# A change to a kernel

A Trainium2 kernel in raw Bass. Each change is traced through the code before it is run; then its result is given, and at the end why.

## The inputs

From the reference program:

~~~python
kernel_name = 'mk_cond_resid_d1_seqx_r2_9e0c90'
_drawn_inputs = setup_inputs
def setup_inputs(seed: int=0):
    np.random.seed(seed)
    _w = jnp.asarray
    def _rec_inputs():
        import jax
        import jax.numpy as jnp
        _rk = jax.random.key(seed)
        x = -0.0003929 + 0.9999 * jax.random.normal(jax.random.fold_in(_rk, 1), (2, 2048, 512), jnp.float32)
        _lenS = 2048 - jax.random.randint(jax.random.fold_in(_rk, 7), (2,), 0, max(1, 2048 // 4) + 1, jnp.int32)
        _lenS2 = 2048 - jax.random.randint(jax.random.fold_in(_rk, 8), (2,), 0, max(1, 2048 // 4) + 1, jnp.int32)
        cond_2048 = 0.00782532 + 1.00527 * jax.random.normal(jax.random.fold_in(_rk, 11), (2, 1024), jnp.float32)
        return (x, cond_2048)
    x, cond_2048 = _rec_inputs()
    def _L0_cond_setup():
        import jax, jax.numpy as jnp
        import numpy as np
        B, S, D_MODEL, D_INNER, D_STATE = (4, 2048, 512, 1024, 16)
        key = jax.random.key(seed)
        ks = jax.random.split(key, 12)
        inp = {'x': jax.random.normal(ks[0], (B, S, D_MODEL), jnp.float32), 't_emb': jax.random.normal(ks[1], (B, D_INNER), jnp.float32), 'W_in': jax.random.normal(ks[2], (2 * D_INNER, D_MODEL), jnp.float32) * 0.02, 'W_conv': jax.random.normal(ks[3], (D_INNER, 1, 4), jnp.float32) * 0.1, 'b_conv': jnp.zeros((D_INNER,), jnp.float32), 'ln_g': jnp.ones((D_INNER,), jnp.float32), 'ln_b': jnp.zeros((D_INNER,), jnp.float32), 'W_xproj': jax.random.normal(ks[4], (3 * D_STATE, D_INNER), jnp.float32) * 0.02, 'W_dt': jax.random.normal(ks[5], (D_STATE, D_STATE), jnp.float32) * 0.01, 'b_dt': jax.random.uniform(ks[6], (D_STATE,), jnp.float32) * 0.1, 'A_log': jax.random.normal(ks[7], (D_STATE,), jnp.float32) * 0.1, 'D': jnp.ones((D_INNER,), jnp.float32) * 0.1, 'W_out': jax.random.normal(ks[8], (D_MODEL, D_INNER), jnp.float32) * 0.02}
        return inp
    _L0_cond_all = _L0_cond_setup()
    _L0_cond_in = {k: v for k, v in _L0_cond_all.items() if k in ('W_in', 'W_conv', 'b_conv', 'ln_g', 'ln_b', 'W_xproj', 'W_dt', 'b_dt', 'A_log', 'D', 'W_out')}
    del _L0_cond_all
    return {'x': x, 'cond_2048': cond_2048, 'L0_cond_W_in': _L0_cond_in['W_in'], 'L0_cond_W_conv': _L0_cond_in['W_conv'], 'L0_cond_b_conv': _L0_cond_in['b_conv'], 'L0_cond_ln_g': _L0_cond_in['ln_g'], 'L0_cond_ln_b': _L0_cond_in['ln_b'], 'L0_cond_W_xproj': _L0_cond_in['W_xproj'], 'L0_cond_W_dt': _L0_cond_in['W_dt'], 'L0_cond_b_dt': _L0_cond_in['b_dt'], 'L0_cond_A_log': _L0_cond_in['A_log'], 'L0_cond_D': _L0_cond_in['D'], 'L0_cond_W_out': _L0_cond_in['W_out']}
def setup_inputs(seed=0):
    import zlib
    import numpy as np
    out = dict(_drawn_inputs(seed))
    spreads = {'L0_cond_b_conv': (0.0, 0.1),
     'L0_cond_ln_g': (1.0, 0.2),
     'L0_cond_ln_b': (0.0, 0.1),
     'L0_cond_D': (0.10000000149011612, 0.6)}
    factors = {'L0_cond_W_dt': 8.0, 'L0_cond_b_dt': 8.0, 'L0_cond_A_log': 8.0}
    for name, (base, spread) in spreads.items():
        noise = np.random.default_rng([zlib.crc32(name.encode()), seed]).standard_normal(out[name].shape)
        drawn = base * np.exp(spread * noise) if base else spread * noise
        out[name] = jnp.asarray(drawn.astype(out[name].dtype))
    for name, factor in factors.items():
        out[name] = (out[name] * factor).astype(out[name].dtype)
    return out
~~~

## The kernel

This version passes the check below. Parts that the changes do not touch are left out, as marked.

~~~python
import numpy as np
import concourse.bass as bass
from concourse import mybir
from contextlib import ExitStack
BATCH, SEQ, DM, DI, NS, TAPS = 2, 2048, 512, 1024, 16, 4
P = 128
DB = DI // P
CB = DM // P
STEPS = BATCH * SEQ // P
SUB = 32
NSUB = P // SUB
NQ = 4
QN = NS // NQ
WAYS = P // NS
TILES = DB * NQ
BANK = 512
CLIP = 10.0
# ... lines 18 to 21 left out
def row_steps():
    return np.arange(P).reshape(WAYS, NS).T.reshape(-1)
def shape_constants():
    s = np.arange(P)
    t = np.arange(P)
    step = row_steps()
    tri = ((s[:, None] <= step[None, :]) & (s[:, None] >= 1)).astype(np.float32)
    shuffle = (t[:, None] == step[None, :]).astype(np.float32)
# ... lines 30 to 64 stand in the diff
        def sb(name, shape, dt=F):
            return S.enter_context(nc.sbuf_tensor(name, shape, dt))
# ... lines 67 to 82 stand in the diff
        row_b = sb("row_b", [P, DI])
        row_d = sb("row_d", [P, DI])
        gw = sb("gw", [P, DB, 3 * NS])
        sums = sb("sums", [P, 2, 3 * NS])
        conv_b = sb("conv_b", [P, BATCH, DB])
# ... lines 88 to 93 left out
        xr = sb("xr", [P, BATCH, DB, TAPS - 1 + P])
        conv = sb("conv", [P, DB, P])
        xcT = sb("xcT", [P, DB, P])
# ... lines 97 to 102 left out
        xn = sb("xn", [P, 2, DI])
        xh = sb("xh", [P, DI], H)
        xl = sb("xl", [P, DI], H)
        st = sb("st", [P, 2, 6])
        mom = sb("mom", [P, 2])
        tiny = sb("tiny", [P, 8])
        z = sb("z", [P, 3 * NS])
        z1 = sb("z1", [P, 3 * NS])
        z2 = sb("z2", [P, 3 * NS])
# ... lines 112 to 132 stand in the diff
        ts = sb("ts", [P, 2, NSUB, 2, NS * SUB], H)
        upper = sb("upper", [P, RING, BANK])
        ks = sb("ks", [P, 2, NS, P])
        kend = sb("kend", [P, 2, DB, NS])
        kT = sb("kT", [P, 2, 4, 4, P])
# ... lines 138 to 144 stand in the diff
        ps_flip = S.enter_context(nc.psum_tensor("ps_flip", [P, 2, BANK], F))
        ps_job = S.enter_context(nc.psum_tensor("ps_job", [P, 2, BANK], F))
        def since(eng, name, value):
            if isinstance(value, int) and value <= 0:
# ... lines 149 to 163 stand in the diff
        def exists(k, off):
            return not isinstance(k, int) or 0 <= k + off < STEPS
        def bank_free(pe, k, m):
            kk, mm = k, m
            while True:
                mm -= 2
                if mm < 0:
# ... lines 171 to 190 left out
        for g in range(2):
            part = slice(g * DB // 2, (g + 1) * DB // 2)
            pieces.append((w_out_dram[:, g], w_out[:, 0, part], w_out[:, 1, part]))
        def staged_like(n, piece):
            flat = staged[n % 2]
            return flat if len(piece.shape) == 2 else flat.rearrange("p (c d) -> p c d", d=piece.shape[2])
# ... lines 197 to 203 stand in the diff
            for p in range(2):
                carry = A["carry"].rearrange("r (j c) -> r j c", j=NSUB)
                loads.append((ts[96:128, p].rearrange("r j v c -> r j (v c)"), carry))
                for r in (0, 32):
                    loads.append((xs[r:r + 1, p], A["ones16"].rearrange("o (j d) -> o j d", j=NSUB)))
            for dst, src in loads:
                sp.dma_start(dst, src).then_inc(sem["const_in"], 16)
            for n, (src, _, _) in enumerate(pieces):
                since(sp, "w_high", n - 1)
                since(sp, "w_low", n - 1)
                sp.dma_start(staged_like(n, src), src).then_inc(sem[f"w_piece{n % 2}"], 16)
# ... lines 215 to 217 left out
            def body(k, p):
# ... lines 219 to 222 left out
                if exists(k, 2):
# ... lines 224 to 229 left out
                    sp.dma_start(xf[:], xT_dram[b, :, :, bass.ds(c * P, P)]).then_inc(sem["xT_in"], 16)
                if exists(k, -1):
                    b, c = chunk(-1)
                    if not (isinstance(k, int) and k < 2):
                        sp.wait_ge(sem[f"out_done{p}"], 16 * ((k - p) // 2))
                    sp.dma_start(res[:], x_dram[b, bass.ds(c * P, P), :]).then_inc(sem["res_in"], 16)
                if exists(k, 1):
# ... lines 237 to 242 stand in the diff
                        sp.dma_start(xs[1:SUB, pn, jj], xh[a + 1:a + SUB]).then_inc(xstack, 16)
                        sp.dma_start(xs[SUB + 1:2 * SUB, pn, jj], xh[a + 1:a + SUB]).then_inc(xstack, 16)
                    sp.wait_ge(sem["xl_done"], j + 1)
# ... lines 246 to 251 stand in the diff
                        sp.wait_ge(sem["xT_low"], k + 3)
                    else:
                        sp.wait_ge(sem["xs_low"], k + 1)
                        sp.wait_ge(sem["xs_high"], k + 1)
                    sp.dma_start(xf[:], xTs_dram[b, :, :, bass.ds(c * P, P)]).then_inc(sem["xs_in"], 16)
                if exists(k, -1):
                    b, c = chunk(-1)
# ... lines 259 to 265 stand in the diff
                                         bnd16[:, h, v].rearrange("n (j t) -> n j t", j=NSUB)
                                         ).then_inc(sem["bound_out"], 16)
                    sp.wait_ge(sem["bound_out"], 64 * (j + 1))
                    for h in range(2):
# ... lines 270 to 275 stand in the diff
                        for r, half in ((0, tth), (SUB, ttl), (2 * SUB, tth)):
                            lead = 0 if r == 2 * SUB else 1
                            rows = half[a + lead:a + SUB].rearrange("s (o n) t -> s o (n t)", o=1)
# ... lines 279 to 294 stand in the diff
        @block.tensor
        def _(pe):
            mm = nc.tensor.matmul
            tr = nc.tensor.transpose
            pe.wait_ge(sem["const_in"], N_CONST)
            pe.wait_ge(sem["prep"], 1)
            for i, row in enumerate((row_g, row_b, row_d)):
# ... lines 302 to 308 left out
            for i, src in enumerate((gw, bw)):
                for c in range(DB):
                    last = mm(ps_up[:, i, 0:3 * NS], ones, src[:, c], start=(c == 0), stop=(c == DB - 1))
# ... lines 312 to 317 left out
            def job(k, p, m, part):
                _, parts, name, i, off, per = JOBS[m]
# ... lines 320 to 323 left out
                ps = ps_job[:, m % 2]
                ready = sem[name + "_ready"]
                half = slice(i * BANK, (i + 1) * BANK)
# ... lines 327 to 331 left out
                if name == "xr":
                    for e in share(4):
                        d = (4 * i + e) * P
                        for c in range(CB):
                            for n, (a, b) in enumerate(PASSES):
                                last = mm(ps[:, e * P:(e + 1) * P], w_in[:, a, c, d:d + P], x16[:, b, c, :],
                                          start=(c == n == 0), stop=(c == CB - 1 and n == 2))
                elif name == "gate":
                    for c in share(CB):
                        for n, (a, b) in enumerate(PASSES):
                            last = mm(ps, x16[:, a, c, :], w_in[:, b, c, DI + i * BANK:DI + (i + 1) * BANK],
                                      start=(c == n == 0), stop=(c == CB - 1 and n == 2))
                elif name == "xt":
                    for e in range(4):
                        last = tr(ps[:, e * P:(e + 1) * P], xcT[:, 4 * i + e, :], ident)
                elif name == "z":
                    for c in range(DB):
                        last = mm(ps[:, 0:3 * NS], xcT[:, c, :], gw[:, c, :], start=(c == 0), stop=(c == DB - 1))
                elif name == "zT":
                    for e in range(3):
                        last = tr(ps[0:NS, e * P:(e + 1) * P], z[:, e * NS:(e + 1) * NS], ident)
                elif name == "dt":
                    last = mm(ps[0:3 * NS, 0:P], small[:, 0:3 * NS], zT[:, 2, :], start=True, stop=True)
                elif name == "mb":
# ... lines 356 to 381 stand in the diff
                                      start=False, stop=(e == 3))
                elif name == "yT":
                    for e in range(4):
                        d = 4 * i + e
                        last = tr(ps[:, e * P:(e + 1) * P], y[:, d * P:(d + 1) * P], ident)
                elif name == "out":
                    for c in share(DB):
                        for n, (a, b) in enumerate(PASSES):
                            last = mm(ps, yT[:, a, c, :], w_out[:, b, c, :], start=(c == n == 0),
                                      stop=(c == DB - 1 and n == 2))
                if part == parts - 1:
                    last.then_inc(ready, 1)
            def inputs(j, q, name, i):
# ... lines 395 to 400 left out
                elif name == "xt":
                    pe.wait_ge(sem["silu_done"], 2 * j + i + 1)
                elif name == "z":
                    pe.wait_ge(sem["silu_done"], 2 * (j + 1))
                elif name == "zT":
                    pe.wait_ge(sem["zb"], j + 1)
                elif name == "dt":
# ... lines 408 to 419 stand in the diff
                    pe.wait_ge(sem["flip_copied"], TILES * j + NQ * (i + 1))
                    if i == 0:
                        pe.wait_ge(sem["cr_taken"], j + 1)
                    if i % 4 == 0:
                        pe.wait_ge(sem["dx_done"], 2 * j + i // 4 + 1)
                elif name == "yT":
                    pe.wait_ge(sem["y_gated"], 2 * j + i + 1)
                elif name == "out":
                    pe.wait_ge(sem["yT_taken"], 2 * (j + 1))
            def fill(k, p, s):
                g = TILES * k + s
                u, q = divmod(s, NQ)
                if s == 0:
# ... lines 433 to 438 stand in the diff
                    o = ps[:, s % 2].rearrange("d (n t) -> d n t", n=QN)
                    for jj in range(NSUB):
                        last = mm(o[:, :, SUB * jj:SUB * (jj + 1)], xs[:, p, jj, u * P:(u + 1) * P],
                                  ts[:, p, jj, v, q * QN * SUB:(q + 1) * QN * SUB].rearrange("s (n t) -> s n t", n=QN),
                                  start=True, stop=True)
                    last.then_inc(sem[ready], 1)
            def flip(k, p, s):
# ... lines 446 to 451 left out
                for e in range(4):
                    last = tr(ps_flip[:, s % 2, e * P:(e + 1) * P], flat[:, bass.ds(4 * q + e, P, step=NS)], ident)
# ... lines 454 to 473 left out
        def _(act):
            copy, act_fn = nc.scalar.copy, nc.scalar.activation
# ... lines 476 to 478 left out
            for i, row in enumerate((row_g, row_b, row_d)):
                for h in range(2):
# ... lines 481 to 484 left out
                    copy(row[:, h * BANK:(h + 1) * BANK], ps_job[:, n % 2]).then_inc(sem["rowbc_taken"], 1)
            act.wait_ge(sem["sums_ready"], 2)
            copy(sums[:], ps_up[:, :, 0:3 * NS]).then_inc(sem["sums_taken"], 1)
            for n, (_, high, _) in enumerate(pieces):
                act.wait_ge(sem[f"w_piece{n % 2}"], 16 * (n // 2 + 1))
                act_fn(high, staged_like(n, high), ACT.Identity, scale=WS).then_inc(sem["w_high"], 1)
            def bank(name, i=0):
                return ps_job[:, BANK_OF[name, i]]
            def side(k, p, point):
                def take(name, i, off, per):
# ... lines 495 to 511 stand in the diff
                    take("yT", i, -1, 2)
                    since(act, "z_ready", min(k + 2, STEPS) if isinstance(k, int) else k + 2)
                    copy(yT[:, 0, 4 * i:4 * i + 4, :],
                         bank("yT", i).rearrange("d (e t) -> d e t", e=4)).then_inc(sem["yT_high"], 1)
                for i in at("gate", 0):
                    take("gate", i, 0, 2)
                    since(act, "y_gated", 2 * (k - 1) + i + 1)
                    act_fn(gate[:, i * BANK:(i + 1) * BANK], bank("gate", i), ACT.Silu, scale=1 / WS
                           ).then_inc(sem["gate_taken"], 1)
                if point == 23 and exists(k, 1):
                    j, q = k + 1, (p + 1) % 2
                    act.wait_ge(sem["xn_done"], j + 1)
                    since(act, "carry_taken", 2 * j)
                    act_fn(ch[:], xn[:, q], ACT.Square, accum_out=tiny[:, 4:5]).then_inc(sem["squares"], 1)
                    act.wait_ge(sem["squares"], j + 1)
                    act_fn(xh[:], xn[:, q], ACT.Identity).then_inc(sem["xh_done"], 1)
                if point == 25 and exists(k, 2):
                    act.wait_ge(sem["xT_in"], 16 * (k + 3))
                    since(act, "gate_ready", 2 * (k + 1))
                    if isinstance(k, int) and k == -1:
                        act.wait_ge(sem["xr_ready"], 2)
# ... lines 533 to 544 stand in the diff
                    act_fn(xr[:, p, 4 * i:4 * i + 4, TAPS - 1:], bank("xr", i).rearrange("d (e t) -> d e t", e=4),
                           ACT.Identity, scale=1 / WS).then_inc(sem["xr_taken"], 1)
                if point == 46 and exists(k, 1):
                    act.wait_ge(sem["xs_in"], 16 * (k + 2))
                    since(act, "xr_ready", min(2 * (k + 3), 2 * STEPS) if isinstance(k, int) else 2 * (k + 3))
                    since(act, "gate_ready", 2 * (k + 1))
                    copy(x16[:, 0], xf[:]).then_inc(sem["xs_high"], 1)
                if point in (49, 57) and exists(k, 2):
                    i = (point - 49) // 8
                    part = slice(4 * i, 4 * i + 4)
# ... lines 555 to 560 stand in the diff
                    since(act, "xa", k + 2)
                    copy(xc[:, i * BANK:(i + 1) * BANK], bank("xt", i)).then_inc(sem["xt_taken"], 1)
                for i in at("carry", 1):
                    take("carry", i, 1, 2)
                    act.wait_ge(sem[f"xstack_in{1 - p}"], N_XSTACK * pair(k, p, 1))
                    copy(ch[:, i * BANK:(i + 1) * BANK], bank("carry", i)).then_inc(sem["carry16"], 1)
# ... lines 567 to 593 left out
        def _(dve):
            tt, tsc, stt = nc.vector.tensor_tensor, nc.vector.tensor_scalar, nc.vector.scalar_tensor_tensor
            nc.vector.memset(ones, 1.0)
            nc.vector.memset(zeros[:], 0.0)
# ... lines 598 to 605 stand in the diff
            tap0 = 3
            tt(ws[:, 0, :], cols[:, :, tap0], cols[:, :, tap0 + 1], ALU.add).then_inc(sem["p16"], 1)
            tt(ws[:, 1, :], cols[:, :, tap0 + 2], cols[:, :, tap0 + 3], ALU.add).then_inc(sem["p16"], 1)
            dve.wait_ge(sem["p16"], 2)
            tt(ws[:, 2, :], ws[:, 0, :], ws[:, 1, :], ALU.add).then_inc(sem["p16"], 1)
            dve.wait_ge(sem["p16"], 3)
            for b in range(BATCH):
                cond = cols[:, :, 3 + TAPS + b]
                tt(ws[:, 3 + b, :], ws[:, 2, :], cond, ALU.mult).then_inc(sem["p16"], 1)
# ... lines 615 to 625 left out
            def bank(name, i=0):
                return ps_job[:, BANK_OF[name, i]]
            def side(k, p, point):
                j, q = k + 1, (p + 1) % 2
                if point == 0 and exists(k, 1):
# ... lines 631 to 639 left out
                    tsc(tiny[:, 2:3], mom[:, 0:1], -1.0, None, ALU.mult).then_inc(sem["norm_in"], 1)
# ... lines 641 to 645 left out
                if point == 7 and exists(k, 1):
                    dve.wait_ge(sem["rstd"], j + 1)
                    tsc(tiny[:, 3:4], tiny[:, 2:3], tiny[:, 1:2], None, ALU.mult).then_inc(sem["moments"], 1)
                    dve.wait_ge(sem["z_taken"], j + 1)
                    stt(z2[:], z1[:], tiny[:, 1:2], sums[:, 1, :], ALU.mult, ALU.add).then_inc(sem["z1"], 1)
                if point == 25 and exists(k, 1):
# ... lines 652 to 658 stand in the diff
                    dve.wait_ge(sem["dt_taken"], j + 1)
                    since(dve, "weighted", j)
                    tsc(ad[:], th[:], a01[:, 1:2], 1.0, ALU.mult, ALU.add).then_inc(sem["ad"], 1)
                    dve.wait_ge(sem["ad"], j + 1)
                    nc.vector.tensor_tensor_scan(pf[:, 1, 1:], ad[:, 1:], zeros[:, 1:], 1.0,
# ... lines 664 to 717 stand in the diff
                    dve.wait_ge(sem["cr_ready"], k + 1)
                    since(dve, "y_ready", DB * k)
                    rep = bank("cr")[:, 0:P].rearrange("r (g e i) -> r g e i", g=4, e=4)
                    d = delta.rearrange("r (o i) -> r o i", o=1).broadcast_to([P, 4, WAYS])
                    for e in range(4):
                        last = tt(cst[:, :, e, WAYS * e:WAYS * (e + 1)], rep[:, :, e], d, ALU.mult)
                    last.then_inc(sem["cr_taken"], 1)
                for i in range(2):
# ... lines 726 to 728 left out
                    stt(yT[:, 1, 4 * i:4 * i + 4, :], bank("yT", i).rearrange("d (e t) -> d e t", e=4), 1.0,
                        yT[:, 0, 4 * i:4 * i + 4, :], ALU.mult, ALU.subtract).then_inc(sem["yT_taken"], 1)
                if point == LAST["out", 0] and exists(k, -1):
                    dve.wait_ge(sem["out_ready"], k)
# ... lines 733 to 735 left out
                dve.wait_ge(sem["y_ready"], DB * k + u + 1)
# ... lines 737 to 772 left out
        def _(pool):
            tt, tsc = nc.gpsimd.tensor_tensor, nc.gpsimd.tensor_scalar
            pool.wait_ge(sem["const_in"], N_CONST)
            pool.wait_ge(sem["halo_set"], 2)
            pool.wait_ge(sem["prep"], 1)
            pool.wait_ge(sem["rowbc_taken"], 6)
            def body(k, p):
                j, q = k + 1, (p + 1) % 2
                for s in range(TILES):
# ... lines 782 to 789 left out
                        tt(xn[:, q], xn[:, q], row_b[:], ALU.add).then_inc(sem["xn_done"], 1)
                    if s == 6 and exists(k, -1):
                        gated(k - 1, 1 - p, 1)
                    if s == 10 and exists(k, 1):
                        pool.wait_ge(sem["squares"], j + 1)
                        tt(tiny[:, 5:6], tiny[:, 4:5], halfs[:, 1:2], ALU.pow).then_inc(sem["root"], 1)
                        pool.wait_ge(sem["root"], j + 1)
                        carrier(p, 2 * TAPS)
                        tsc(tiny[:, 6:7], tiny[:, 5:6], 1.0, 0.0, ALU.min, ALU.max).then_inc(sem["nrm"], 1)
                        pool.wait_ge(sem["xh_done"], j + 1)
                        since(pool, f"stack_in{1 - q}", N_STACK * pair(k, p, 0))
                        tt(xl[:], xn[:, q], xh[:], ALU.subtract).then_inc(sem["xl_done"], 1)
                    if s == 13 and exists(k, 2):
                        pool.wait_ge(sem["xT_high"], k + 3)
                        tt(x16[:, 1], xf[:], x16[:, 0], ALU.subtract).then_inc(sem["xT_low"], 1)
# ... lines 805 to 817 stand in the diff
                            tt(dst[:], src[:].rearrange("s (n o) -> s n o", o=1).broadcast_to([P, NS, SUB]), m,
                               ALU.mult).then_inc(sem["tt_done"], 1)
                    if 19 <= s < 27 and exists(k, 2):
                        convolve(k, p, *divmod(s - 19, TAPS))
                    if s == 24 and exists(k, 0):
                        gated(k, p, 0)
            def convolve(k, p, i, tap):
# ... lines 825 to 830 stand in the diff
                    since(pool, "xa", min(k + 2, STEPS) if isinstance(k, int) else k + 2)
                dst = tapped if tap else conv[:]
                if tap >= 2:
                    pool.wait_ge(sem["tap"], 3 * n + tap - 1)
                carrier(p, TAPS * i + tap)
                for d in range(4 * i, 4 * i + 4):
                    off = conv_b[:, p, d:d + 1] if tap == 0 else 0.0
                    last = tsc(dst[:, d, :], xr[:, p, d, tap:tap + P], cols[:, d, 3 + tap:4 + tap], off,
                               ALU.mult, ALU.add)
                last.then_inc(sem["tap_made"], 1)
# ... lines 841 to 848 left out
            def gated(k, p, i):
                pool.wait_ge(sem["y_taken"], DB * k + 4 * (i + 1))
                pool.wait_ge(sem["gate_taken"], 2 * k + i + 1)
                half = slice(i * BANK, (i + 1) * BANK)
# ... lines 853 to 855 left out
def kernel(x, cond_2048, L0_cond_W_in, L0_cond_W_conv, L0_cond_b_conv, L0_cond_ln_g, L0_cond_ln_b,
# ... lines 857 to 879 left out
    ins, aps = {}, {}
    for name, a in arrays.items():
        a = np.ascontiguousarray(a)
        ins[f"in_{name}"] = a
# ... lines 884 to 890 stand in the diff
~~~

## The check

Each version is built for the chip and then run in the instruction-level simulator with its race detector on. The run must end, and the outputs must be finite and agree with the reference within bounds. A version can fail by a data race, a semaphore race, a deadlock, NaN or inf, wrong values, a read of memory that it has not written, or a refusal by the build. The simulator fills memory that was never written with NaN and refuses most reads of bytes that still belong to an earlier tile.

## Change 1, to the kernel above

~~~diff
--- before.py
+++ after.py
@@ -30,35 +30,33 @@
     r = np.arange(SUB)
     sub = ((r[:, None] <= r[None, :]) & (r[:, None] >= 1)).astype(np.float32)
     sub = np.tile(sub, (NSUB, 1))
-    heads = np.array([SUB * jj for jj in range(NSUB)] + [P - 1])
+    heads = np.array([P - 1] + [SUB * jj for jj in range(1, NSUB)])
     prefix = ((s[:, None] <= heads[None, :]) & (s[:, None] >= 1)).astype(np.float32)
     delta = np.tile(np.eye(WAYS, dtype=np.float32), (NS, 1))
     low = np.where((s % SUB) >= NS, -1.0, 0.0).astype(np.float32)[:, None]
     c128 = np.concatenate([np.eye(P, dtype=np.float32), tri, shuffle, sub, prefix, delta, low], axis=1)
-    twice = np.tile(np.eye(NS, dtype=np.float32), (1, P // NS))
-    twice[:, SUB:] = 0.0
     spread = np.repeat(np.eye(NS, dtype=np.float32), WAYS, axis=1)
-    c16 = np.concatenate([twice, spread], axis=1)
     carry = np.zeros((2, NS, NSUB, 2, NS, SUB), np.float16)
     for n in range(NS):
-        carry[:, n, 1:, :, n, :] = -1.0
+        carry[:, n, 1:, :, n, :] = 1.0
         carry[:, n, 0, :, n, 0] = 1.0
     ones = np.ones((1, NSUB * DI), np.float16)
-    return {"c128": c128, "c16": c16, "carry": carry.reshape(2 * NS, -1), "ones16": ones}
+    return {"c128": c128, "spread": spread, "carry": carry.reshape(2 * NS, -1), "ones16": ones}
 SEMS = """
 xT_in xs_in xT_high xT_low xs_high xs_low w_piece0 w_piece1 w_high w_low res_in out_done0 out_done1 const_in
 xstack_in0 xstack_in1 stack_in0 stack_in1 bound_out bound_in0 bound_in1
 rows_ready ones_ready gw_ready sums_ready sums_taken halo_set prep rowbc_ready rowbc_taken p16 act_prep
 lower_ready upper_ready upper_copied scanned flipped flip_copied
 xr_ready xr_taken xt_ready xt_taken z_ready z_taken zT_ready zT_taken dt_ready dt_taken
-mb_ready mb_taken cr_ready cr_taken hin_ready hin_taken carry_ready carry_taken
+mb_ready mb_taken cr_ready cr_taken carry_ready carry_taken
 hend_ready hend_taken y_ready y_taken yT_ready yT_taken gate_ready gate_taken
 out_ready out_taken
 conv_done tap tap_made silu_done stats aggr rstd moments z1 zb ad scan_p recip weighted bound16 bound_all
 norm_in xa xg xn_done xh_done xl_done yT_high squares root nrm nb16 tt_done dx_done kend_done y_gated h1_done
 carry16
+row_out row_in h1_in0 h1_in1 h_scaled decay0 h1_high h1_low h1_raw
 """.split()
-def build(nc, A, out, scratch):
+def build(nc, A, out, scratch, row_dram):
     F, H = mybir.dt.float32, mybir.dt.float16
     ALU, ACT = mybir.AluOpType, mybir.ActivationFunctionType
     with ExitStack() as S:
@@ -67,16 +65,14 @@
         sem = {n: S.enter_context(nc.semaphore(n)) for n in SEMS}
         w_in = sb("w_in", [P, 2, CB, 2 * DI], H)
         w_out = sb("w_out", [P, 2, DB, DM], H)
-        c128 = sb("c128_sb", [P, 3 * P + SUB + NSUB + 1 + WAYS + 1])
+        c128 = sb("c128_sb", [P, 3 * P + SUB + NSUB + WAYS + 1])
         at = 0
         parts = []
-        for width in (P, P, P, SUB, NSUB + 1, WAYS, 1):
+        for width in (P, P, P, SUB, NSUB, WAYS, 1):
             parts.append(c128[:, at:at + width])
             at += width
         ident, tri, shuffle, submask, prefix, delta, neg_low = parts
-        c16 = sb("c16_sb", [NS, 2 * P])
-        twice = c16[:, 0:P]
-        spread = c16[:, P:2 * P]
+        spread = sb("spread_sb", [NS, P])
         cols = sb("cols_sb", [P, DB, 3 + TAPS + BATCH])
         small = sb("small_sb", [NS, 3 * NS + 2])
         row_g = sb("row_g", [P, DI])
@@ -112,21 +108,22 @@
         zT = sb("zT", [NS, 3, P])
         th = sb("th", [NS, P])
         ad = sb("ad", [NS, P])
-        a0 = sb("a0", [NS, 2])
+        first_decay = sb("first_decay", [NS, 1])
         pf = sb("pf", [NS, 2, P])
         p_end = sb("p_end", [NS, 2])
         bc = sb("bc", [NS, 2, 2, P])
-        bnd = sb("bnd", [NS, 2, P])
         bnd16 = sb("bnd16", [NS, 2, 2, P], H)
         mT = sb("mT", [P, 2, P])
         nbh = sb("nbh", [P, NS], H)
         nbl = sb("nbl", [P, NS], H)
-        bq = sb("bq", [P, NS])
-        bqm = sb("bqm", [P, 2, NSUB + 1, 2, NS])
+        bqm = sb("bqm", [P, 2, NSUB, 2, NS], H)
         cst = sb("cst", [P, 4, 4, SUB])
         tth = sb("tth", [P, NS, SUB], H)
         ttl = sb("ttl", [P, NS, SUB], H)
-        h1 = sb("h1", [NS, 2, DI])
+        h1 = sb("h1", [NS, DI])
+        lend = sb("lend", [NS, 2, DI])
+        xn0 = conv[0:NS].rearrange("n c t -> n (c t)")
+        h16 = xcT[0:NS].rearrange("n c t -> n (c t)").bitcast(H).rearrange("n (h d) -> n h d", h=2)
         ch = xh
         cc = xl
         xs = sb("xs", [P, 2, NSUB, DI], H)
@@ -138,7 +135,7 @@
         gate = sb("gate", [P, DI])
         y = sb("y", [P, DI])
         ones = y[:, 0:P]
-        dx = sb("dx", [P, DI])
+        dx = sb("dx", [P, BANK])
         res = sb("res", [P, DM])
         ps_low = S.enter_context(nc.psum_tensor("ps_low", [P, 2, BANK], F))
         ps_up = S.enter_context(nc.psum_tensor("ps_up", [P, 2, BANK], F))
@@ -149,15 +146,14 @@
                 return
             eng.wait_ge(sem[name], value)
         JOBS = [(0, 1, "z", 0, 1, 1), (2, 2, "y", 6, -1, 8), (4, 1, "yT", 0, -1, 2),
-                (5, 4, "gate", 0, 0, 2), (10, 2, "y", 7, -1, 8), (12, 2, "hend", 0, -1, 2),
-                (14, 1, "cr", 0, 0, 1), (15, 2, "hend", 1, -1, 2), (17, 4, "gate", 1, 0, 2),
+                (5, 4, "gate", 0, 0, 2), (10, 2, "y", 7, -1, 8), (12, 1, "hend", 0, -1, 2),
+                (14, 1, "cr", 0, 0, 1), (15, 1, "hend", 1, -1, 2), (17, 4, "gate", 1, 0, 2),
                 (21, 1, "yT", 1, -1, 2), (22, 2, "y", 0, 0, 8), (24, 5, "out", 0, -1, 1),
                 (29, 1, "zT", 0, 1, 1), (30, 2, "y", 1, 0, 8), (32, 1, "dt", 0, 1, 1),
                 (33, 4, "xr", 0, 2, 2), (37, 2, "y", 2, 0, 8), (39, 1, "mb", 0, 1, 1),
-                (40, 4, "xr", 1, 2, 2), (44, 2, "y", 3, 0, 8), (46, 1, "hin", 0, 1, 2),
-                (47, 1, "hin", 1, 1, 2), (49, 2, "carry", 0, 1, 2), (51, 2, "y", 4, 0, 8),
-                (53, 2, "carry", 1, 1, 2), (56, 1, "xt", 0, 2, 2), (58, 2, "y", 5, 0, 8),
-                (60, 1, "xt", 1, 2, 2)]
+                (40, 4, "xr", 1, 2, 2), (44, 2, "y", 3, 0, 8), (47, 2, "carry", 0, 1, 2),
+                (50, 2, "y", 4, 0, 8), (52, 2, "carry", 1, 1, 2), (56, 1, "xt", 0, 2, 2),
+                (58, 2, "y", 5, 0, 8), (60, 1, "xt", 1, 2, 2)]
         assert len(JOBS) % 2 == 0
         LAST = {(name, i): first + parts - 1 for first, parts, name, i, _, _ in JOBS}
         BANK_OF = {(name, i): m % 2 for m, (_, _, name, i, _, _) in enumerate(JOBS)}
@@ -197,7 +193,7 @@
         block = S.enter_context(nc.Block())
         @block.sync
         def _(sp):
-            loads = [(c128[:], A["c128"]), (c16[:], A["c16"]),
+            loads = [(c128[:], A["c128"]), (spread[:], A["spread"]),
                      (cols[:], A["cols"]), (wx, A["wxT"].rearrange("(c p) m -> p c m", p=P)),
                      (small[:], A["small"]),
                      (row_g[0:1], A["rows"][0:1]), (row_b[0:1], A["rows"][1:2]), (row_d[0:1], A["rows"][2:3])]
@@ -237,6 +233,9 @@
                     j, pn = k + 1, (p + 1) % 2
                     xstack, stack = sem[f"xstack_in{pn}"], sem[f"stack_in{pn}"]
                     since(sp, "upper_ready", TILES * k)
+                    sp.wait_ge(sem["xn_done"], j + 1)
+                    since(sp, "row_in", 16 * j)
+                    sp.dma_start(row_dram, xn[0:1, pn]).then_inc(sem["row_out"], 16)
                     sp.wait_ge(sem["xh_done"], j + 1)
                     for jj in range(NSUB):
                         a = SUB * jj
@@ -246,6 +245,9 @@
                     for jj in range(NSUB):
                         a = SUB * jj
                         sp.dma_start(xs[2 * SUB:3 * SUB, pn, jj], xl[a:a + SUB]).then_inc(xstack, 16)
+                    sp.wait_ge(sem["row_out"], 16 * (j + 1))
+                    sp.wait_ge(sem["silu_done"], 2 * (j + 1))
+                    sp.dma_start(xn0, row_dram.broadcast_to([NS, DI])).then_inc(sem["row_in"], 16)
                     b, c = chunk(1)
                     if exists(k, 2):
                         sp.wait_ge(sem["xT_high"], k + 3)
@@ -259,7 +261,7 @@
                     sp.wait_ge(sem["out_taken"], k)
                     sp.dma_start(out[b, bass.ds(c * P, P), :], res[:]).then_inc(sem[f"out_done{b}"], 16)
                 if exists(k, 1):
-                    sp.wait_ge(sem["bound_all"], j + 1)
+                    sp.wait_ge(sem["bound_all"], 2 * (j + 1))
                     for h in range(2):
                         for v in range(2):
                             sp.dma_start(scratch[h, :, v].rearrange("j n t -> n j t"),
@@ -270,6 +272,10 @@
                         sp.dma_start(ts[SUB * h:SUB * h + 1, pn].rearrange("o j v c -> o (j v c)"),
                                      scratch[h].rearrange("(o j) v n t -> o (j v n t)", o=1)
                                      ).then_inc(sem[f"bound_in{pn}"], 16)
+                    sp.wait_ge(sem["h1_low"], j + 1)
+                    for h in range(2):
+                        row = 3 * SUB + NS * h
+                        sp.dma_start(xs[row:row + NS, pn, 0], h16[:, h]).then_inc(sem[f"h1_in{pn}"], 16)
                     sp.wait_ge(sem["tt_done"], 2 * (j + 1))
                     for jj in range(NSUB):
                         a = SUB * jj
@@ -279,16 +285,20 @@
                             sp.dma_start(ts[r + lead:r + SUB, pn, jj],
                                          rows.broadcast_to([SUB - lead, 2, NS * SUB])).then_inc(stack, 16)
                     sp.wait_ge(sem["carry_taken"], 2 * j + 2)
-                    for jj in range(NSUB):
+                    for jj in range(1, NSUB):
                         sp.dma_start(xs[3 * SUB:P, pn, jj], cc[SUB * jj:SUB * jj + SUB]).then_inc(stack, 16)
             steps(sp, body)
             for b in range(BATCH):
                 sp.wait_ge(sem[f"out_done{b}"], 16 * (STEPS // BATCH))
             sp.wait_ge(sem["bound_out"], 64 * STEPS)
+            sp.wait_ge(sem["row_out"], 16 * STEPS)
         N_CONST = 16 * 14
         N_XSTACK = 16 * 3 * NSUB
-        N_STACK = 16 * (3 * NSUB + NSUB)
+        N_STACK = 16 * (3 * NSUB + NSUB - 1)
         N_BOUND = 16 * 2
+        N_H1 = 16 * 2
+        def first_chunk(j):
+            return isinstance(j, int) and j < BATCH
         def pair(k, p, off):
             q = (p + off) % 2
             return (k + off - q) // 2 + 1
@@ -356,26 +366,18 @@
                     mm(ps[:, 0:P], bc[:, q, 0, :], bc[:, q, 1, :], start=True, stop=True)
                     last = tr(ps[:, P:P + NS], bc[:, q, 0, :], ident[0:NS, 0:NS])
                 elif name == "cr":
-                    last = mm(ps[:, 0:P], spread, bc[:, q, 1, :], start=True, stop=True)
-                elif name == "hin":
-                    last = mm(ps[0:3 * NS], z[0:1, :], xn[0:1, q, half], start=True, stop=True)
+                    last = mm(ps[:, 0:P], spread[:], bc[:, q, 1, :], start=True, stop=True)
                 elif name == "carry":
-                    if part == 0:
-                        mm(ps, twice, h1[:, q, half], start=True, stop=False)
-                    if part == parts - 1:
-                        last = mm(ps, bqm[:, q, 0:NSUB].rearrange("s j d n -> s (j d n)"), xn[:, q, half],
-                                  start=False, stop=True)
+                    for a, b in (((0, 0),), ((0, 1), (1, 0)))[part]:
+                        last = mm(ps, bqm[:, a].rearrange("s j d n -> s (j d n)"), (xh, xl)[b][:, half],
+                                  start=(a == b == 0), stop=(a == 1))
                 elif name == "hend":
-                    if part == 0:
-                        mm(ps[0:NS], bqm[:, q, NSUB, 0, :], xn[:, q, half], start=True, stop=False)
-                    if part == parts - 1:
-                        for e in range(4):
-                            last = mm(ps[0:NS, e * P:(e + 1) * P], kend[:, q, 4 * i + e, :], ident,
-                                      start=False, stop=(e == 3))
+                    for e in range(4):
+                        last = tr(ps[0:NS, e * P:(e + 1) * P], kend[:, q, 4 * i + e, :], ident)
                 elif name == "y":
                     if part == 0:
                         mm(ps[:, 0:P], mT[:, q, :], xn[:, q, i * P:(i + 1) * P], start=True, stop=False)
-                        mm(ps[:, 0:P], shuffle, dx[:, i * P:(i + 1) * P], start=False, stop=False)
+                        mm(ps[:, 0:P], shuffle, dx[:, i % 4 * P:(i % 4 + 1) * P], start=False, stop=False)
                     for e in share(4):
                         for g in range(4):
                             last = mm(ps[SUB * g:SUB * (g + 1), 0:P], cst[:, g, e, :], kT[:, i % 2, g, e, :],
@@ -408,12 +410,10 @@
                     pe.wait_ge(sem["zT_taken"], j + 1)
                 elif name in ("mb", "cr"):
                     pe.wait_ge(sem["weighted"], j + 1)
-                elif name == "hin":
-                    pe.wait_ge(sem["zb"], j + 1)
-                    pe.wait_ge(sem["xn_done"], j + 1)
                 elif name == "carry":
                     pe.wait_ge(sem["mb_taken"], j + 1)
-                    pe.wait_ge(sem["h1_done"], 2 * j + i + 1)
+                    pe.wait_ge(sem["xh_done"], j + 1)
+                    pe.wait_ge(sem["xl_done"], j + 1)
                 elif name == "hend":
                     pe.wait_ge(sem["kend_done"], DB * (j + 1))
                 elif name == "y":
@@ -433,6 +433,7 @@
                     pe.wait_ge(sem[f"xstack_in{p}"], N_XSTACK * pair(k, p, 0))
                     pe.wait_ge(sem[f"stack_in{p}"], N_STACK * pair(k, p, 0))
                     pe.wait_ge(sem[f"bound_in{p}"], N_BOUND * pair(k, p, 0))
+                    pe.wait_ge(sem[f"h1_in{p}"], N_H1 * pair(k, p, 0))
                 for v, ps, free, ready in ((1, ps_up, "upper_copied", "upper_ready"),
                                            (0, ps_low, "scanned", "lower_ready")):
                     since(pe, free, g - 1)
@@ -495,17 +496,12 @@
                     act.wait_ge(sem[name + "_ready"], (k + off) * per + i + 1)
                 def at(name, off, per=2):
                     return [i for i in range(per) if LAST[name, i] == point and exists(k, off)]
-                for i in at("hend", -1):
-                    q = (p + 1) % 2
-                    take("hend", i, -1, 2)
-                    act_fn(h1[:, q, i * BANK:(i + 1) * BANK], bank("hend", i)[0:NS], ACT.Identity,
-                           scale=p_end[:, q:q + 1]).then_inc(sem["hend_taken"], 1)
                 if point == 17 and exists(k, 1):
                     j, q = k + 1, (p + 1) % 2
                     act.wait_ge(sem["moments"], j + 1)
                     act.wait_ge(sem["xt_taken"], 2 * (j + 1))
                     since(act, "y_ready", DB * k)
-                    since(act, "hend_ready", 2 * k)
+                    since(act, "row_out", 16 * k)
                     act_fn(xn[:, q], xc[:], ACT.Identity, scale=tiny[:, 1:2],
                            bias=tiny[:, 3:4]).then_inc(sem["xa"], 1)
                 for i in at("yT", -1):
@@ -533,12 +529,21 @@
                     copy(x16[:, 0], xf[:]).then_inc(sem["xT_high"], 1)
                 for _ in at("zT", 1, 1):
                     take("zT", 0, 1, 1)
+                    since(act, "h1_raw", k + 1)
                     copy(zT[:], bank("zT")[0:NS, 0:3 * P].rearrange("n (e t) -> n e t", e=3)
                          ).then_inc(sem["zT_taken"], 1)
                 for _ in at("dt", 1, 1):
                     take("dt", 0, 1, 1)
                     act_fn(th[:], bank("dt")[0:NS, 0:P], ACT.Tanh, bias=small[:, 3 * NS:3 * NS + 1]
                            ).then_inc(sem["dt_taken"], 1)
+                if point == 34 and exists(k, 1) and not first_chunk(k + 1):
+                    act.wait_ge(sem["hend_taken"], 2 * k)
+                    act.wait_ge(sem["decay0"], k + 2)
+                    act_fn(h1[:], h1[:], ACT.Identity, scale=first_decay[:]).then_inc(sem["h_scaled"], 1)
+                if point == 38 and exists(k, 1):
+                    act.wait_ge(sem["h1_done"], k + 2)
+                    since(act, "out_ready", k)
+                    copy(h16[:, 0], h1[:]).then_inc(sem["h1_high"], 1)
                 for i in at("xr", 2):
                     take("xr", i, 2, 2)
                     since(act, "conv_done", 2 * (k + 1) + i + 1)
@@ -555,6 +560,8 @@
                     act.wait_ge(sem["tap"], 6 * (k + 2) + 3 * (i + 1))
                     since(act, "z_ready", min(k + 2, STEPS) if isinstance(k, int) else k + 2)
                     since(act, "out_ready", k)
+                    if exists(k, 1):
+                        act.wait_ge(sem[f"h1_in{1 - p}"], N_H1 * pair(k, p, 1))
                     act_fn(xcT[:, part], conv[:, part], ACT.Silu).then_inc(sem["silu_done"], 1)
                 for i in at("xt", 2):
                     take("xt", i, 2, 2)
@@ -598,8 +605,9 @@
             nc.vector.memset(halfs[:, 0:1], -0.5)
             nc.vector.memset(halfs[:, 1:2], 0.5)
             nc.vector.memset(pf[:, 1, 0:1], 1.0)
-            nc.vector.memset(cst[:], 0.0)
-            nc.vector.memset(bqm[:], 0.0).then_inc(sem["prep"], 1)
+            nc.vector.memset(bnd16[:, :, :, 0:1], 0.0)
+            nc.vector.memset(p_end[:], 1.0)
+            nc.vector.memset(cst[:], 0.0).then_inc(sem["prep"], 1)
             dve.wait_ge(sem["const_in"], N_CONST)
             tt(gw[:], wx, cols[:, :, 0:1].broadcast_to([P, DB, 3 * NS]), ALU.mult).then_inc(sem["gw_ready"], 1)
             tt(bw, wx, cols[:, :, 1:2].broadcast_to([P, DB, 3 * NS]), ALU.mult).then_inc(sem["gw_ready"], 1)
@@ -652,7 +660,6 @@
                     dve.wait_ge(sem["nrm"], j + 1)
                     dve.wait_ge(sem["z1"], j + 1)
                     since(dve, "zT_ready", j)
-                    since(dve, "hin_ready", 2 * j)
                     nc.vector.tensor_copy(z[:, NS:3 * NS], z2[:, NS:3 * NS])
                     tsc(z[:, 0:NS], z2[:, 0:NS], tiny[:, 6:7], None, ALU.mult).then_inc(sem["zb"], 1)
                 if point == LAST["dt", 0] + 1 and exists(k, 1):
@@ -664,54 +671,73 @@
                                                  ALU.mult, ALU.add).then_inc(sem["scan_p"], 1)
                     dve.wait_ge(sem["scan_p"], j + 1)
                     nc.vector.reciprocal(pf[:, 0], pf[:, 1]).then_inc(sem["recip"], 1)
-                    since(dve, "hend_taken", 2 * k)
+                    if not first_chunk(j):
+                        since(dve, "h_scaled", k - 1)
+                    tt(first_decay[:], ad[:, 0:1], p_end[:, q:q + 1], ALU.mult).then_inc(sem["decay0"], 1)
+                    dve.wait_ge(sem["recip"], j + 1)
+                    dve.wait_ge(sem["decay0"], j + 1)
                     nc.vector.tensor_copy(p_end[:, q:q + 1], pf[:, 1, P - 1:P])
-                    nc.vector.tensor_copy(a0[:, q:q + 1], ad[:, 0:1])
-                    dve.wait_ge(sem["recip"], j + 1)
                     since(dve, "y_ready", DB * k)
                     tt(bc[:, q, 0], zT[:, 0], pf[:, 0], ALU.mult)
                     tt(bc[:, q, 1].rearrange("n (r i) -> n i r", i=WAYS), zT[:, 1].rearrange("n (i r) -> n i r", r=NS),
                        pf[:, 1].rearrange("n (i r) -> n i r", r=NS), ALU.mult).then_inc(sem["weighted"], 1)
                     since(dve, "bound_out", 64 * j)
-                    nc.vector.memset(bnd[:, :, 0:1], 0.0)
-                    tsc(bnd[:, 0, 1:], pf[:, 0, 1:], -CLIP, None, ALU.mult)
-                    tsc(bnd[:, 1, 1:], pf[:, 0, 1:], CLIP, None, ALU.mult).then_inc(sem["bound16"], 1)
-                    dve.wait_ge(sem["bound16"], 2 * j + 1)
-                    nc.vector.tensor_copy(bnd16[:, 0], bnd[:]).then_inc(sem["bound16"], 1)
-                    dve.wait_ge(sem["bound16"], 2 * j + 2)
-                    tt(bnd16[:, 1], bnd[:], bnd16[:, 0], ALU.subtract).then_inc(sem["bound_all"], 1)
+                    for v, clip in enumerate((-CLIP, CLIP)):
+                        tsc(bnd16[:, 0, v, 1:], pf[:, 0, 1:], clip, None, ALU.mult).then_inc(sem["bound16"], 1)
+                    for v, clip in enumerate((-CLIP, CLIP)):
+                        dve.wait_ge(sem["bound16"], 2 * j + v + 1)
+                        stt(bnd16[:, 1, v, 1:], pf[:, 0, 1:], clip, bnd16[:, 0, v, 1:], ALU.mult,
+                            ALU.subtract).then_inc(sem["bound_all"], 1)
                 if point == LAST["mb", 0] and exists(k, 1):
                     dve.wait_ge(sem["mb_ready"], j + 1)
                     b = bank("mb")
                     since(dve, "tt_done", 2 * j)
                     tt(mT[:, q], b[:, 0:P], tri, ALU.mult)
                     tsc(nbh[:], b[:, P:P + NS], -1.0, None, ALU.mult).then_inc(sem["nb16"], 1)
-                    nc.vector.tensor_copy(bq[:], b[:, P:P + NS]).then_inc(sem["nb16"], 1)
-                    dve.wait_ge(sem["nb16"], 3 * j + 2)
+                    dve.wait_ge(sem["nb16"], 2 * j + 1)
                     stt(nbl[:], b[:, P:P + NS], -1.0, nbh[:], ALU.mult, ALU.subtract).then_inc(sem["nb16"], 1)
-                    for d in range(2):
-                        last = tt(bqm[:, q, :, d], bq[:].rearrange("s (o n) -> s o n", o=1).broadcast_to([P, NSUB + 1, NS]),
-                                  prefix.rearrange("s (j o) -> s j o", o=1).broadcast_to([P, NSUB + 1, NS]), ALU.mult)
+                    dve.wait_ge(sem["nb16"], 2 * j + 2)
+                    since(dve, "carry_ready", 2 * j)
+                    for h, src in enumerate((nbh, nbl)):
+                        for d in range(2):
+                            last = tt(bqm[:, h, :, d],
+                                      src[:].rearrange("s (o n) -> s o n", o=1).broadcast_to([P, NSUB, NS]),
+                                      prefix.rearrange("s (j o) -> s j o", o=1).broadcast_to([P, NSUB, NS]),
+                                      ALU.mult)
                     last.then_inc(sem["mb_taken"], 1)
                 for i in range(2):
-                    if point != LAST["hin", i] or not exists(k, 1):
+                    if point != LAST["hend", i] or not exists(k, -1):
                         continue
                     half = slice(i * BANK, (i + 1) * BANK)
-                    dve.wait_ge(sem["hin_ready"], 2 * j + i + 1)
-                    if isinstance(k, int) and j < BATCH:
-                        nc.vector.tensor_copy(h1[:, q, half], bank("hin", i)[0:NS]).then_inc(sem["hin_taken"], 1)
+                    dve.wait_ge(sem["hend_ready"], 2 * (k - 1) + i + 1)
+                    dve.wait_ge(sem["carry_taken"], 2 * k)
+                    if exists(k, 0):
+                        dve.wait_ge(sem["h1_high"], k + 1)
+                        dve.wait_ge(sem["h1_low"], k + 1)
+                    stt(h1[:, half], lend[:, (k - 1) % 2 if isinstance(k, int) else (p + 1) % 2, half], -1.0,
+                        bank("hend", i)[0:NS], ALU.mult, ALU.add).then_inc(sem["hend_taken"], 1)
+                if point == 35 and exists(k, 1):
+                    dve.wait_ge(sem["row_in"], 16 * (j + 1))
+                    if first_chunk(j):
+                        since(dve, "h1_high", j)
+                        since(dve, "h1_low", j)
+                        tsc(h1[:], xn0, zT[:, 0, 0:1], None, ALU.mult).then_inc(sem["h1_raw"], 1)
                     else:
-                        dve.wait_ge(sem["hend_taken"], 2 * (j - 2) + i + 1)
-                        stt(h1[:, q, half], h1[:, q, half], a0[:, q:q + 1], bank("hin", i)[0:NS],
-                            ALU.mult, ALU.add).then_inc(sem["hin_taken"], 1)
-                    dve.wait_ge(sem["hin_taken"], 2 * j + i + 1)
-                    tsc(h1[:, q, half], h1[:, q, half], CLIP, -CLIP, ALU.min, ALU.max).then_inc(sem["h1_done"], 1)
+                        dve.wait_ge(sem["h_scaled"], k)
+                        stt(h1[:], xn0, zT[:, 0, 0:1], h1[:], ALU.mult, ALU.add).then_inc(sem["h1_raw"], 1)
+                    dve.wait_ge(sem["h1_raw"], j + 1)
+                    tsc(h1[:], h1[:], CLIP, -CLIP, ALU.min, ALU.max).then_inc(sem["h1_done"], 1)
+                if point == 38 and exists(k, 1):
+                    dve.wait_ge(sem["h1_high"], j + 1)
+                    tt(h16[:, 1], h1[:], h16[:, 0], ALU.subtract).then_inc(sem["h1_low"], 1)
                 for i in range(2):
                     if point != LAST["carry", i] + 1 or not exists(k, 1):
                         continue
                     half = slice(i * BANK, (i + 1) * BANK)
                     dve.wait_ge(sem["carry16"], 2 * j + i + 1)
                     dve.wait_ge(sem[f"xstack_in{q}"], N_XSTACK * pair(k, p, 1))
+                    since(dve, "hend_taken", 2 * k)
+                    nc.vector.tensor_copy(lend[:, q, half], bank("carry", i)[0:NS])
                     stt(cc[:, half], ch[:, half], neg_low, bank("carry", i), ALU.mult, ALU.add
                         ).then_inc(sem["carry_taken"], 1)
                 if point == LAST["cr", 0] and exists(k, 0):
@@ -805,13 +831,13 @@
                     if s == 27 and exists(k, 1):
                         pool.wait_ge(sem["xs_high"], k + 2)
                         tt(x16[:, 1], xf[:], x16[:, 0], ALU.subtract).then_inc(sem["xs_low"], 1)
-                    if s in (2, 11) and exists(k, 0):
-                        i = s // 11
+                    if s in (6, 23) and exists(k, 0):
+                        i = s // 23
                         half = slice(i * BANK, (i + 1) * BANK)
-                        since(pool, "y_ready", DB * (k - 1) + 4 * (i + 1))
-                        tt(dx[:, half], xn[:, p, half], row_d[:, half], ALU.mult).then_inc(sem["dx_done"], 1)
+                        since(pool, "y_ready", DB * k + 4 * i)
+                        tt(dx[:], xn[:, p, half], row_d[:, half], ALU.mult).then_inc(sem["dx_done"], 1)
                     if s == 21 and exists(k, 1):
-                        pool.wait_ge(sem["nb16"], 3 * (j + 1))
+                        pool.wait_ge(sem["nb16"], 2 * (j + 1))
                         since(pool, f"stack_in{1 - q}", N_STACK * pair(k, p, 0))
                         m = submask.rearrange("s (o t) -> s o t", o=1).broadcast_to([P, NS, SUB])
                         for src, dst in ((nbh, tth), (nbl, ttl)):
@@ -825,6 +851,8 @@
                 n = 2 * (k + 2) + i
                 part = slice(4 * i, 4 * i + 4)
                 if tap == 0:
+                    if exists(k, 1):
+                        pool.wait_ge(sem["h1_raw"], k + 2)
                     pool.wait_ge(sem["xr_taken"], n + 1)
                     since(pool, "silu_done", n - 1)
                 if tap == 1:
@@ -884,7 +912,8 @@
         aps[name] = nc.dram_tensor(f"in_{name}", a.shape, mybir.dt.from_np(a.dtype), kind="ExternalInput").ap()
     out = nc.dram_tensor(_OUT, (BATCH, SEQ, DM), mybir.dt.float32, kind="ExternalOutput").ap()
     scratch = nc.dram_tensor("bounds_dram", (2, NSUB, 2, NS, SUB), mybir.dt.float16, kind="Internal").ap()
-    build(nc, aps, out, scratch)
+    row = nc.dram_tensor("row_dram", (1, DI), mybir.dt.float32, kind="Internal").ap()
+    build(nc, aps, out, scratch, row)
     r = run_bass_kernel_spmd(nc, [ins], core_ids=[0])
     rows = np.asarray(r.results[0][_OUT]).reshape(BATCH, SEQ // P, P, DM)
     return rows[:, :, np.argsort(row_steps())].reshape(BATCH, SEQ, DM)
~~~

### Trace

1. Hunks in order.
 - Constants: `heads` becomes [127,32,64,96], `twice` goes, `carry` for jj≥1 turns +1; `row_out`, `row_in`, `h1_in*`, `h_scaled`, `decay0`, `h1_high/low/raw` are added.
 - Tiles: `bqm` is fp16 with one generation, `h1` is single, `lend` is new, `xn0` aliases `conv`, `h16` aliases `xcT`, `dx` is halved; `bnd`, `bq`, `a0` go.
 - `JOBS`: `hin` goes, `hend` has one part, `carry` moves to 47 and 52.
 - SP: row through DRAM, `h1_in` DMAs, three `cc` DMAs.
 - PE: fp16 `carry`, transposing `hend`.
 - ACT: `h1` scaling, `h16` high.
 - DVE: `first_decay`, bounds, `bqm`, `lend`, `h1`.
 - Pool: `dx` at s=6 and 23, `h1_raw` before tap 0.
 - Host: `row_dram`.

2. Algebra. Output row of `carry` is 32j+16d+n. Rows 0..15 use head 127 and hold −Σ over s=1..127, since `nbh` is −b. `lend` copies them, and `h1 = -lend + hend` gives +Σ plus transposed `kend`, the sum the old `hend` accumulated. For jj=1..3 the payload is negated while `carry` goes −1 to +1. For jj=0 the old prefix was empty and the payload was `h1`; now `h16` goes there directly, 16 high and 16 low rows. The products xh·nbh, xl·nbh and xh·nbl omit only low·low.

3. Decay. Old: a0·(p_end·hend)+hin. New: `first_decay = ad[:,0]*p_end[:,q]`, with p_end still from step j−2 because the overwrite waits `decay0`. Then `xn0*zT[:,0,0:1] + h1`. Row 0 of `xn` is time 0 and `zT[:,0]` is the B part. Does ACT count right? `h_scaled` first rises at j=2 (k=1), so after step j it is j−1=k; DVE waits k at point 35, and k−1 before rewriting `first_decay`. Both agree. k=−1 and 0 must be plain integers, because `exists(0,-1)` must be false, so `first_chunk` holds for j=0,1.

4. Single `h1`. In iteration k, points 12 and 15 write the end of step k−1, and points 34/35 turn it into the start of step k+1, same batch. The earlier content (start of step k) has readers `h1_high` and `h1_low`; DVE waits both at k+1. For k=0, j=1 the branch waits both at 1. At k=STEPS `exists(k,0)` is false, but both counters had reached STEPS and were waited on one iteration before.

5. `lend` slots: k=−1 (p=1) writes q=0; k=1 reads (1−1)%2=0. A middle trip writes slot (k+1)%2 after `hend_taken` 2k, the last reader of that slot.

6. `xn0` over `conv`. The row_in DMA waits `silu_done` 2(j+1), which covers every reader of step j's conv, and `row_out` 16(j+1). Could Pool's tap 0 overwrite it before DVE reads? `convolve` waits `h1_raw` k+2 = j+1 when `exists(k,1)`. At k=−2 there is no row. `row_dram` reuse waits `row_in` 16j. `xn[:,q]` is rewritten at point 17 after `row_out` 16k, the DMA of step k−1. One row DMA is in flight at a time, so no partial 16 from another fills a wait.

7. `h16` over `xcT`. The `z_ready` wait before the `yT` copy suggests `yT` shares those bytes; its definition is left out. ACT at point 38 waits `h1_done`, which follows `zT` and so PE's `z` job and all xcT reads, and `out_ready` k, which covers `out` reading `yT`. DVE's low half waits `h1_high`. `silu` then waits `h1_in{1-p}`. At k=STEPS−2 there is no silu; the next writer is the `yT` copy, behind PE's job at point 4, after `fill` at s=0 waited `h1_in`. That closes the last trip too.

8. `xs[96:128,pn,0]`. Previous readers are fills of step k−1. `upper_ready` 32k alone leaves the final lower matmuls open, but `xn_done` j+1 rests on ACT's `y_ready` 8k, whose y7 was issued later on PE; matmuls complete in program order. The rows of jj=0 get only `h1_in`, two DMAs, N_H1=32. `N_STACK`=16·15 matches 12+3.

9. `ch`=`xh`, `cc`=`xl`. The `carry` matmuls now read both. ACT overwrites half i only after `carry_ready` for i; carry 1 reads the other half. `cc` half i follows `carry16`. The next `xh` waits `carry_taken` 2j. `bqm` is rewritten after `carry_ready` 2j.

10. Same-engine DVE reads: `bound16` is waited at 2j+v+1 before each `stt`; `bound_all` is 2 per step and SP waits 2(j+1). `nb16` is 2 per step, and Pool waits 2(j+1). Column 0 of `bnd16` is set to zero once and never rewritten. `p_end` starts at 1.0. `prep` moves to the last memset, still one.

11. `zT` rewrite: ACT waits `h1_raw` k+1, the reader from step k, a later DVE op than the `bc` reads. Removed `hin_ready` guarded `z` against a job that no longer exists; `zT_ready` j remains. Removed `hend_ready` guarded `xn`, which `hend` no longer reads.

12. `dx` at 512 columns. s=6 waits y_ready 8k; `gated` just before it already waits y_taken 8k. s=23 waits 8k+4 (y3, point 45). Is a cycle possible? y3 needs `dx_done` 2k+1 only, and y4 at point 50 needs 2k+2. At s=24 `gated` already waited y_taken 8k+4, so only tap 0 of half 1 moves later, and tap 1 of that half came behind y3 anyway. Some of Pool's tap lines are left out.

13. Banks: 26 jobs, even. hend0 and hend1 are indices 5 and 7, both bank 1; hend0 is taken by DVE at point 12. carry0/carry1 are 20 and 22, bank 0, and carry0 is taken at 49 before 52. `lend` and `cc` reads both precede `carry_taken`. The four transposes write disjoint columns and accumulate nothing.

14. Waiting chain: Pool s=10 `xl_done`, SP row_in, DVE 33 `decay0`, ACT 34 `h_scaled`, DVE 35, ACT 38, DVE 38, SP `h1_in`, ACT 49. Each link points forward. SP's `h1_low` wait comes before `tt_done`, and neither needs a later SP action.

15. Legality: each new `stt` has one PSUM input, `h16` slices are [16,1024] fp16, and the [P,512] float32 output of the fp16 `carry` matmuls fits a bank. Per-partition bytes: +4096 for h1/lend, against −2048, −1024, −768, −512, −64 and a few; net negative.

16. Nothing printed fails. The riskiest access is the `h16`/`xn0` reuse of `xcT` and `conv`, closed by `h1_in{1-p}` before `silu` and `h1_raw` before tap 0. Residual risk is in the unseen tap and bank_free lines. The forecast is a pass.

Verdict before the run: it passes the check (chance of passing: 84 in 100).

### Result

The version passed the check.

## Why change 1 passed

A near version failed with a data race:

~~~text
RaceCondition: Single-core race (core 0)
WRITE(p_end) without proper synchronization with prior op READ(p_end) which is DVE instruction #41, but this WRITE is only synchronized with DVE instructions through #39.
Prior Instruction I-7985 : DVE TensorTensor out=[dt.float32@first_decay_set:[[1, 16], [1, 1]]] in=[dt.float32@ad_set:[[128, 16], [1, 1]], dt.float32@p_end_set:[[2, 16], [1, 1]]] op=AluOpType.mult  update:S[decay0]++1
Current Instruction I-7986 : DVE TensorCopy out=[dt.float32@p_end_set:[[2, 16], [1, 1]]] in=[dt.float32@pf_set+255:[[256, 16], [1, 1]]] 
~~~

From that version to this one:

~~~diff
--- before.py
+++ after.py
@@ -675,6 +675,7 @@
                         since(dve, "h_scaled", k - 1)
                     tt(first_decay[:], ad[:, 0:1], p_end[:, q:q + 1], ALU.mult).then_inc(sem["decay0"], 1)
+                    dve.wait_ge(sem["recip"], j + 1)
+                    dve.wait_ge(sem["decay0"], j + 1)
                     nc.vector.tensor_copy(p_end[:, q:q + 1], pf[:, 1, P - 1:P])
-                    dve.wait_ge(sem["recip"], j + 1)
                     since(dve, "y_ready", DB * k)
                     tt(bc[:, q, 0], zT[:, 0], pf[:, 0], ALU.mult)
~~~

The place most easily broken is the reuse of `p_end[:, q:q + 1]`. `tt(first_decay[:], ad[:, 0:1], p_end[:, q:q + 1], ALU.mult)` reads the decay of step j−2. The `tensor_copy` behind it on the same DVE queue overwrites that slot.

`dve.wait_ge(sem["decay0"], j + 1)` between them keeps it right, because `decay0` is incremented by the reading instruction and first reaches j+1 at step j.

The near version lacks that wait and has the `recip` wait below the copy. Its message names the pair: I-7985, DVE #41, reads `p_end_set` and updates `decay0`; I-7986 writes `p_end_set` while synchronized only through #39. The moved `recip` wait alone likely would not cover #41, since `reciprocal` is issued before the `tt` (not run).

The rule comes from the message: the checker wants a same-engine write after read on DVE properly synchronized, here by a semaphore. The Trainium skill's VectorE page measures stale same-engine read-after-write, but does not measure this write-after-read, so harm on a chip is unclear.

In the old kernel `p_end` was read by ACT, and `since(dve, "hend_taken", 2 * k)` ordered the copy; the DVE reader is new.

The trace in hindsight. The forecast was right. Step 3 decided it: the p_end overwrite "waits `decay0`". It did not dwell on the queue neighbours, and step 16 ranked the `h16`/`xn0` reuse as riskiest.

Step 12 is false: "tap 1 of that half came behind y3 anyway". At s=24 `convolve` stands before `gated(k, p, 0)`, so tap 1 was issued ahead of that wait. Taps 0 and 1 both move behind y3, and only taps 2 and 3, at s=25 and s=26, already stood there. No cycle follows.

Step 15 is false: "each new `stt` has one PSUM input". The `bnd16` and `xn0` ones have none; only the `hend` one has one.

Step 7 guessed that `yT` shares `xcT`'s bytes. Steps 12 and 16 left the tap and `bank_free` lines open; the pass settles both for the simulator only.

To carry over. When a change adds a DVE instruction that reads a buffer which the next DVE instruction overwrites, check that a wait that covers that reader (here one on the semaphore it increments), or an explicit drain, stands between them, not only a wait on an earlier DVE instruction's.
